# A change to a kernel

A Trainium2 kernel in Tile. Each change is traced through the code before it is run; then its result is given, and at the end why.

## The inputs

From the reference program:

~~~python
kernel_name = 'mk_prb_d1_jaxref_r8_d39e0a'
_drawn_inputs = setup_inputs
def setup_inputs(seed: int=0):
    np.random.seed(seed)
    _w = jnp.asarray
    def _L0_attn_setup():
        import jax, jax.numpy as jnp
        import numpy as np
        NUM_BUCKETS = 63
        def _rp_bucket(N):
            rel = jnp.arange(N)[None, :] - jnp.arange(N)[:, None]
            half = NUM_BUCKETS // 2
            return (jnp.clip(rel, -half, half) + half).astype(jnp.int32)
        key = jax.random.key(seed)
        ks = jax.random.split(key, 7)
        B, N, C, H = (4, 128, 128, 16)
        hd = C // H
        g = lambda k, shp, sc: jax.random.normal(k, shp, jnp.float32) * sc
        return {'x': g(ks[0], (B, N, C), 1.0), 'w_qkv': g(ks[1], (3 * C, C), C ** (-0.5)), 'w_proj': g(ks[2], (C, C), C ** (-0.5)), 'b_proj': jnp.zeros((C,), jnp.float32), 'rpe_q_table': g(ks[3], (H, hd, NUM_BUCKETS), 0.02), 'rpe_k_table': g(ks[4], (H, hd, NUM_BUCKETS), 0.02), 'rpe_v_table': g(ks[5], (H, NUM_BUCKETS, hd), 0.02)}
    _L0_attn_in = _L0_attn_setup()
    def _L0_ffn_setup():
        import jax, jax.numpy as jnp
        import numpy as np
        E = 64
        K = 6
        CAP = 64
        ROUTE_SCALE = 1.0
        key = jax.random.key(seed)
        ks = jax.random.split(key, 9)
        B, S, D, I = (2, 128, 128, 88)
        SI = 2 * I
        s = 0.02
        return {'x': jax.random.normal(ks[0], (B, S, D), jnp.float32), 'gate_w': jax.random.normal(ks[1], (E, D), jnp.float32) * s, 'gate_b': jnp.zeros((E,), jnp.float32), 'w1': jax.random.normal(ks[2], (E, I, D), jnp.float32) * s, 'w2': jax.random.normal(ks[3], (E, D, I), jnp.float32) * s, 'w3': jax.random.normal(ks[4], (E, I, D), jnp.float32) * s, 'ws1': jax.random.normal(ks[5], (SI, D), jnp.float32) * s, 'ws2': jax.random.normal(ks[6], (D, SI), jnp.float32) * s, 'ws3': jax.random.normal(ks[7], (SI, D), jnp.float32) * s}
    _L0_ffn_in = _L0_ffn_setup()
    _d = {'L0_attn_x': _L0_attn_in['x'], 'L0_attn_w_qkv': _L0_attn_in['w_qkv'], 'L0_attn_w_proj': _L0_attn_in['w_proj'], 'L0_attn_b_proj': _L0_attn_in['b_proj'], 'L0_attn_rpe_q_table': _L0_attn_in['rpe_q_table'], 'L0_attn_rpe_k_table': _L0_attn_in['rpe_k_table'], 'L0_attn_rpe_v_table': _L0_attn_in['rpe_v_table'], 'L0_ffn_gate_w': _L0_ffn_in['gate_w'], 'L0_ffn_gate_b': _L0_ffn_in['gate_b'], 'L0_ffn_w1': _L0_ffn_in['w1'], 'L0_ffn_w2': _L0_ffn_in['w2'], 'L0_ffn_w3': _L0_ffn_in['w3'], 'L0_ffn_ws1': _L0_ffn_in['ws1'], 'L0_ffn_ws2': _L0_ffn_in['ws2'], 'L0_ffn_ws3': _L0_ffn_in['ws3']}
    _x0 = _d['L0_attn_x']
    _d['L0_attn_x'] = jax.random.normal(jax.random.fold_in(jax.random.key(seed), 1), (4, 1024, 128), dtype=_x0.dtype)
    del _x0
    return _d
def setup_inputs(seed=0):
    import zlib
    import numpy as np
    out = dict(_drawn_inputs(seed))
    spreads = {'L0_attn_b_proj': (0.0, 0.367), 'L0_ffn_gate_b': (0.0, 0.8)}
    factors = {'L0_attn_rpe_q_table': 39.96,
     'L0_attn_rpe_k_table': 64.0,
     'L0_attn_rpe_v_table': 16.493,
     'L0_ffn_gate_w': 8.0,
     'L0_ffn_w1': 8.0,
     'L0_ffn_w2': 8.0,
     'L0_ffn_w3': 8.0,
     'L0_ffn_ws1': 8.0,
     'L0_ffn_ws2': 8.0,
     'L0_ffn_ws3': 8.0}
    for name, (base, spread) in spreads.items():
        noise = np.random.default_rng([zlib.crc32(name.encode()), seed]).standard_normal(out[name].shape)
        drawn = base * np.exp(spread * noise) if base else spread * noise
        out[name] = jnp.asarray(drawn.astype(out[name].dtype))
    for name, factor in factors.items():
        out[name] = (out[name] * factor).astype(out[name].dtype)
    return out
~~~

## The kernel

This version passes the check below.

~~~python
from contextlib import ExitStack
import numpy as np
import concourse.bass as bass
import concourse.tile as tile
from concourse import mybir
from concourse._compat import with_exitstack
F32 = mybir.dt.float32
I32 = mybir.dt.int32
AF = mybir.ActivationFunctionType
ALU = mybir.AluOpType
AX = mybir.AxisListType
P = 128
B, N, C = 4, 1024, 128
T = B * N
H, HD = 16, 8
PAD = 32
NP = N + 2 * PAD
SCALE = HD ** -0.5
EXT = 191
NEG = -1.0e30
E, TOPK, CAP, FI, SI = 64, 6, 64, 88, 176
UNITS = 16
SLOTS = 32
@with_exitstack
def attention_moe_kernel(ctx: ExitStack, tc: tile.TileContext, ins: dict, out: bass.AP):
    nc = tc.nc
    pe, act, dve, pool = nc.tensor, nc.scalar, nc.vector, nc.gpsimd
    ctx.enter_context(tc.manual_schedule(engines={mybir.EngineType.PE}))
    def mm(o, lhsT, rhs, start, stop=True):
        pe.matmul(o, lhsT, rhs, start=start, stop=stop, skip_group_check=True)
    def flip(o, in_, start):
        pe.matmul(o, in_, ident, start=start, stop=True, is_transpose=True, skip_group_check=True)
    cp = ctx.enter_context(tc.tile_pool(name="const", bufs=1))
    wk = ctx.enter_context(tc.tile_pool(name="work", bufs=2))
    ps2 = ctx.enter_context(tc.tile_pool(name="ps2", bufs=2, space=bass.MemoryType.PSUM))
    ps1 = ctx.enter_context(tc.tile_pool(name="ps1", bufs=3, space=bass.MemoryType.PSUM))
    pacc = ctx.enter_context(tc.tile_pool(name="acc", bufs=1, space=bass.MemoryType.PSUM))
    def psum(name):
        return ps2.tile([P, 2, 512], F32, tag="ps2", name=name)
    def bank(name):
        return ps1.tile([P, 512], F32, tag="ps1", name=name)
    def load(name, eng, src=None, shape=None, p=None):
        src = ins[name] if src is None else src
        t = (p or cp).tile(list(src.shape) if shape is None else shape, F32, tag=name, name=name)
        eng.dma_start(t, src)
        return t
    xacc = cp.tile([P, T // P, C], F32, name="xacc")
    x_t = ins["x"].rearrange("(n p) c -> p n c", p=P)
    for b in range(B):
        (nc.sync if b % 2 == 0 else nc.scalar).dma_start(xacc[:, 8 * b : 8 * b + 8, :], x_t[:, 8 * b : 8 * b + 8, :])
    ident = load("ident", nc.scalar)
    eps = cp.tile([P, 1], F32, name="eps")
    dve.memset(eps, 1e-5)
    mask_q = load("mask_q", nc.scalar)
    mask_k = load("mask_k", nc.scalar)
    mask_s = load("mask_s", nc.scalar)
    s_sel = load("s_sel", nc.scalar)
    scl_u = load("scl_u", nc.scalar)
    pat_u = load("pat_u", nc.scalar)
    pat_l = load("pat_l", nc.scalar)
    pat_k = load("pat_k", nc.scalar)
    wv = load("w_v", nc.sync)
    wp = load("w_proj", nc.sync)
    rv_ul = cp.tile([P, 2, 4, 36], F32, name="rv_ul")
    nc.sync.dma_start(rv_ul.rearrange("p a g r -> p (a g r)"), ins["rv_ul"].partition_broadcast(P))
    b_proj = cp.tile([P, C], F32, name="b_proj")
    nc.sync.dma_start(b_proj, ins["b_proj"].partition_broadcast(P))
    wq = cp.tile([P, 512], F32, name="wq")
    wkk = cp.tile([P, 512], F32, name="wkk")
    wqr = cp.tile([P, 1024], F32, name="wqr")
    wkr = cp.tile([P, 512], F32, name="wkr")
    with tc.tile_pool(name="setup", bufs=1) as sp:
        bm = load("head_mask", nc.sync, p=sp)
        tabs = load("tab_ends", nc.sync, p=sp)
        diff = sp.tile([P, 1], F32, name="diff")
        dve.tensor_sub(diff, tabs[:, 0:1], tabs[:, 1:2])
        for name, w_sb, w_rep, cols in (
            ("q", wq, wqr, ((9, tabs[:, 1:2]), (11, diff))),
            ("k", wkk, wkr, ((10, tabs[:, 2:3]), (12, tabs[:, 3:4]))),
        ):
            w_nat = load("w_" + name, nc.sync, p=sp)
            sel = load("sel_" + name, nc.scalar, p=sp)
            selv = sel.rearrange("p (h r) -> p h r", r=32)
            for r, s in cols:
                dve.tensor_scalar(selv[:, :, r], bm, s, SCALE, ALU.mult, ALU.mult)
            pw = psum("p_w" + name)
            mm(pw[:, 0, :], w_nat, sel, True)
            dve.tensor_copy(w_sb, pw[:, 0, :])
            rep = load("rep_" + name, nc.scalar, p=sp)
            for c in range(rep.shape[1] // 512):
                pw = psum(f"p_r{name}{c}")
                mm(pw[:, 0, :], w_nat, rep[:, 512 * c : 512 * c + 512], True)
                act.copy(w_rep[:, 512 * c : 512 * c + 512], pw[:, 0, :])
    xs_d = nc.dram_tensor("xs_rows", (T + 1, C + E), F32).ap()
    y_d = nc.dram_tensor("y_rows", (T + CAP, C), F32).ap()
    m_d = nc.dram_tensor("m_rows", (2, 4, N), F32).ap()
    s_d = nc.dram_tensor("s_rows", (2, 4, N), F32).ap()
    r_d = nc.dram_tensor("r_rows", (2, 4, N), F32).ap()
    def rows_of(d, b):
        return d[N * b : N * b + N, :].rearrange("(n p) c -> p n c", p=P)
    xnT = cp.tile([P, B, NP], F32, name="xnT")
    pool.memset(xnT[:, :, 0:PAD], 0.0)
    pool.memset(xnT[:, :, PAD + N : NP], 0.0)
    def layer_norm(b):
        mv = wk.tile([P, 8, 2], F32, tag="mv", name=f"mv{b}")
        for t in range(8):
            st = wk.tile([P, 6], F32, tag="st", name=f"st{b}_{t}", bufs=4)
            dve.bn_stats(st, xacc[:, 8 * b + t, :])
            dve.bn_aggr(mv[:, t, :], st)
        rstd = wk.tile([P, 8], F32, tag="rstd", name=f"rstd{b}")
        act.activation(rstd, mv[:, :, 1], AF.Sqrt, bias=eps)
        dve.reciprocal(rstd, rstd)
        px = psum(f"pxT{b}")
        xr = wk.tile([P, 8, C], F32, tag="et", name=f"xr{b}", bufs=4)
        for t in range(8):
            xn = xr[:, t, :]
            dve.tensor_scalar(xn, xacc[:, 8 * b + t, :], mv[:, t, 0:1], rstd[:, t : t + 1], ALU.subtract, ALU.mult)
            flip(px[:, t // 4, 128 * (t % 4) : 128 * (t % 4) + 128], xn, t % 4 == 0)
        xv = xacc[:, 8 * b : 8 * b + 8, :]
        pool.tensor_tensor(xv, xv, b_proj.unsqueeze(1).to_broadcast([P, 8, C]), ALU.add)
        nc.sync.dma_start(rows_of(xs_d, b)[:, :, 0:C], xr)
        act.copy(xnT[:, b, PAD : PAD + N], px.rearrange("p c i -> p (c i)"))
    gather_i = cp.tile([CAP, E], I32, name="gather_i")
    scatter_i = cp.tile([CAP, E], I32, name="scatter_i")
    def zero_rows():
        zero = wk.tile([P, 8, C], F32, tag="o", name="zero", bufs=1)
        pool.memset(zero, 0.0)
        nc.sync.dma_start(xs_d[T : T + 1, :], zero.rearrange("p n c -> p (n c)")[0:1, 0 : C + E])
        for b in range(B):
            nc.sync.dma_start(rows_of(y_d, b), zero)
        nc.sync.dma_start(y_d[T : T + CAP, :], zero[0:CAP, 0, :])
    def route(b, rp, key, gw, gb, back, tok_val, slot_c):
        pg = bank(f"pg{b}")
        for t in range(8):
            mm(pg[:, E * t : E * t + E], xnT[:, b, PAD + 128 * t : PAD + 128 * t + 128], gw, t == 0)
        lg = pg.rearrange("p (t e) -> p t e", e=E)
        sc = rp.tile([P, 8, E], F32, tag="sc", name=f"sc{b}")
        red = rp.tile([P, 2, 8], F32, tag="red", name=f"red{b}", bufs=2)
        dve.reduce_max(red[:, 0], lg, axis=AX.X)
        dve.tensor_tensor(sc, lg, red[:, 0].unsqueeze(2).to_broadcast([P, 8, E]), ALU.subtract)
        act.activation(sc, sc, AF.Exp)
        yield
        dve.tensor_reduce(red[:, 1], sc, axis=AX.X, op=ALU.add)
        dve.reciprocal(red[:, 1], red[:, 1])
        dve.tensor_tensor(sc, sc, red[:, 1].unsqueeze(2).to_broadcast([P, 8, E]), ALU.mult)
        nc.sync.dma_start(rows_of(xs_d, b)[:, :, C : C + E], sc)
        bi = rp.tile([P, 8, E], F32, tag="bi", name=f"bi{b}")
        mr = rp.tile([P, 8, E], F32, tag="mr", name=f"mr{b}")
        dve.tensor_tensor(bi, sc, gb.unsqueeze(1).to_broadcast([P, 8, E]), ALU.add)
        for k in range(TOPK):
            yield
            dve.reduce_max(red[:, 0], bi, axis=AX.X)
            dve.tensor_tensor(mr, bi, red[:, 0].unsqueeze(2).to_broadcast([P, 8, E]), ALU.is_equal)
            dve.tensor_tensor(mr, mr, back.unsqueeze(1).to_broadcast([P, 8, E]), ALU.mult)
            dve.reduce_max(red[:, 1], mr, axis=AX.X)
            dve.tensor_tensor(mr, mr, red[:, 1].unsqueeze(2).to_broadcast([P, 8, E]), ALU.is_equal)
            dve.scalar_tensor_tensor(bi, mr, NEG, bi, ALU.mult, ALU.add)
        yield
        dve.tensor_scalar(mr, bi, NEG / 2, None, ALU.is_lt)
        dve.tensor_tensor(mr, mr, tok_val[:, 8 * b : 8 * b + 8].unsqueeze(2).to_broadcast([P, 8, E]), ALU.mult)
        kr = slice(E * (b // 2), E * (b // 2) + E)
        pk = psum(f"pkey{b}")
        for t in range(8):
            mm(pk[kr, t // 4, 128 * (t % 4) : 128 * (t % 4) + 128], mr[:, t, :], ident, t % 4 == 0)
        act.copy(key[kr, N * (b % 2) : N * (b % 2) + N], pk[kr].rearrange("p c i -> p (c i)"))
        yield
    def slots(rp, key, slot_c):
        part = rp.tile([P, CAP], F32, name="part")
        both = rp.tile([E, 2, CAP], F32, name="both")
        first = rp.tile([E, CAP], F32, name="first")
        for k in range(CAP // 8):
            dve.max(part[:, 8 * k : 8 * k + 8], key)
            dve.match_replace(key, part[:, 8 * k : 8 * k + 8], key, 0.0)
            yield
        for k in range(2):
            nc.sync.dma_start(both[:, k, :], part[E * k : E * k + E, :])
        yield
        flat = both.rearrange("e k c -> e (k c)")
        for k in range(CAP // 8):
            dve.max(first[:, 8 * k : 8 * k + 8], flat)
            dve.match_replace(flat, first[:, 8 * k : 8 * k + 8], flat, 0.0)
        pf = bank("pfirst")
        mm(pf[0:CAP, 0:E], first, ident[0:E, 0:E], True)
        tok = rp.tile([CAP, E], F32, name="tok")
        miss = rp.tile([CAP, E], F32, name="miss")
        dve.tensor_scalar(tok, pf[0:CAP, 0:E], -1.0, float(T), ALU.mult, ALU.add)
        dve.tensor_scalar(miss, pf[0:CAP, 0:E], 0.0, slot_c, ALU.is_equal, ALU.mult)
        dve.tensor_copy(gather_i, tok)
        dve.tensor_tensor(miss, miss, tok, ALU.add)
        dve.tensor_copy(scatter_i, miss)
        yield
    def routing_setup(rp):
        gw = load("gate_w", nc.sync, p=rp)
        gb = rp.tile([P, E], F32, name="gb")
        nc.sync.dma_start(gb, ins["gate_b"].partition_broadcast(P))
        back = rp.tile([P, E], F32, name="back")
        nc.sync.dma_start(back, ins["back"].partition_broadcast(P))
        tok_val = load("tok_val", nc.sync, p=rp)
        slot_c = load("slot_c", nc.sync, p=rp)
        key = rp.tile([P, T // 2], F32, name="key")
        return key, gw, gb, back, tok_val, slot_c
    ws1 = load("ws1", nc.sync)
    ws3 = load("ws3", nc.sync)
    ws2 = load("ws2", nc.sync)
    def silu_mul(o, h1, h3):
        act.activation(o, h1, AF.Tanh, scale=0.5)
        dve.scalar_tensor_tensor(o, o, 1.0, h1, ALU.add, ALU.mult)
        dve.scalar_tensor_tensor(o, o, 0.5, h3, ALU.mult, ALU.mult)
    def load_experts(mp, q):
        es = slice(4 * q, 4 * q + 4)
        w1 = mp.tile([C, 4, FI], F32, tag="w1", name=f"w1_{q}")
        w3 = mp.tile([C, 4, FI], F32, tag="w3", name=f"w3_{q}")
        w2 = mp.tile([FI, 4, C], F32, tag="w2", name=f"w2_{q}")
        nc.sync.dma_start(w1, ins["w1"][:, es, :])
        nc.sync.dma_start(w3, ins["w3"][:, es, :])
        nc.sync.dma_start(w2, ins["w2"][:, es, :])
        xg = mp.tile([CAP, 4, C + E], F32, tag="xg", name=f"xg{q}")
        for e in range(4):
            pool.indirect_dma_start(
                out=xg[:, e, :], out_offset=None, in_=xs_d[:, :],
                in_offset=bass.IndirectOffsetOnAxis(ap=gather_i[:, 4 * q + e : 4 * q + e + 1], axis=0),
            )
        return w1, w3, w2, xg
    def experts(mp, q, w1, w3, w2, xg):
        px = bank(f"pxg{q}")
        for e in range(4):
            mm(px[:, CAP * e : CAP * e + CAP], xg[:, e, 0:C], ident[0:CAP, 0:CAP], e == 0)
        xgT = mp.tile([C, 4 * CAP], F32, tag="xgT", name=f"xgT{q}", bufs=1)
        dve.tensor_copy(xgT, px[:, 0 : 4 * CAP])
        yield
        ph = bank(f"ph{q}").rearrange("p (k x) -> p k x", k=2)
        for k, w in ((0, w1), (1, w3)):
            for e in range(4):
                mm(ph[0:FI, k, CAP * e : CAP * e + CAP], w[:, e, :], xgT[:, CAP * e : CAP * e + CAP], e == 0 and k == 0)
        hs = mp.tile([FI, 4 * CAP], F32, tag="hs", name=f"hs{q}", bufs=1)
        silu_mul(hs, ph[0:FI, 0, :], ph[0:FI, 1, :])
        yield
        py = bank(f"py{q}")
        yw = mp.tile([CAP, 4, C], F32, tag="yw", name=f"yw{q}", bufs=1)
        for e in range(4):
            mm(py[0:CAP, C * e : C * e + C], hs[:, CAP * e : CAP * e + CAP], w2[:, e, :], e == 0)
        x = C + 4 * q
        for e in range(4):
            dve.tensor_scalar_mul(yw[:, e, :], py[0:CAP, C * e : C * e + C], xg[:, e, x + e : x + e + 1])
        for e in range(4):
            pool.indirect_dma_start(
                out=y_d[:, :], out_offset=bass.IndirectOffsetOnAxis(ap=scatter_i[:, 4 * q + e : 4 * q + e + 1], axis=0),
                in_=yw[:, e, :], in_offset=None, compute_op=ALU.add,
            )
        yield
    def shared(mp, k):
        b, c = divmod(k, 2)
        xc = xnT[:, b, PAD + 512 * c : PAD + 512 * c + 512]
        zs = wk.tile([FI, 2, 512], F32, tag="zs", name=f"zs{k}", bufs=1)
        for f in range(2):
            pz = psum(f"pz{k}_{f}")
            for j, w in enumerate((ws1, ws3)):
                mm(pz[0:FI, j, :], w[:, FI * f : FI * f + FI], xc, True)
            silu_mul(zs[:, f, :], pz[0:FI, 0, :], pz[0:FI, 1, :])
            yield
        po = bank(f"pzo{k}")
        for t in range(4):
            for f in range(2):
                mm(po[:, C * t : C * t + C], zs[:, f, C * t : C * t + C], ws2[:, f, :], t == 0 and f == 0)
        xv = xacc[:, 8 * b + 4 * c : 8 * b + 4 * c + 4, :].rearrange("p n c -> p (n c)")
        dve.tensor_tensor(xv, xv, po, ALU.add)
        yield
    class Unit:
        pass
    def heads(p):
        return ((e, 2 * p + e) for e in range(2))
    def score_tables(hg):
        t1 = wk.tile([P, 2, 184], F32, tag="t1", name=f"t1_{hg}", bufs=1)
        t2 = wk.tile([P, 188], F32, tag="t2", name=f"t2_{hg}", bufs=1)
        for h in range(4):
            rk, rq = (bass.AP(ins[n].tensor, (4 * hg + h) * HD * EXT, [[EXT, HD], [1, EXT]]) for n in ("rk_ext", "rq_ext"))
            for r in range(8):
                o = 64 * (h % 2) + 8 * r
                nc.sync.dma_start(t1[o : o + 8, h // 2, :], rk[:, r : r + 184])
            for r in range(4):
                o = 32 * h + 8 * r
                nc.sync.dma_start(t2[o : o + 8, :], rq[:, r : r + 188])
        return t1, t2
    def value_table(hg):
        wt = wk.tile([P, 4, 512], F32, tag="wt", name=f"wt_{hg}", bufs=1)
        nc.sync.dma_start(wt, bass.AP(ins["rv_ext"].tensor, 4 * hg * EXT * HD, [[HD, P], [EXT * HD, 4], [1, 512]]))
        return wt
    one9 = cp.tile([P, 36], F32, name="one9")
    nc.scalar.dma_start(one9, ins["one9"].partition_broadcast(P))
    v0s = []
    for k in range(2):
        v0 = cp.tile([P, 2, 4, 32], F32, name=f"v0_{k}")
        pool.memset(v0, 0.0)
        v0s.append(v0)
    def project(u, U):
        hg, b = divmod(u, B)
        qu = wk.tile([P, N], F32, tag="qu", name=f"qu{u}")
        ql = wk.tile([P, N], F32, tag="ql", name=f"ql{u}")
        kf = wk.tile([P, NP], F32, tag="kf", name=f"kf{u}")
        qm = [wk.tile([P, N], F32, tag=f"qm{p}", name=f"qm{u}_{p}", bufs=1) for p in range(2)]
        km = wk.tile([P, NP], F32, tag="km", name=f"km{u}", bufs=1)
        for t in (kf, km):
            pool.memset(t[:, 0:PAD], 0.0)
            pool.memset(t[:, PAD + N : NP], 0.0)
        pv = [bank(f"pv{u}_{c}") for c in range(2)]
        wvg = wv[:, 36 * hg : 36 * hg + 36]
        windows = []
        for t in range(16):
            o = 36 * (t % 8)
            windows.append((pv[t // 8][:, o : o + 36], 64 * t, t % 8 == 0))
        for m in range(8):
            o = 288 + 36 * (m % 4)
            windows.append((pv[m // 4][:, o : o + 36], PAD + 128 * m, False))
        def rows(name, w, o, n_windows):
            p = psum(f"{name}{u}")
            for c in range(2):
                mm(p[:, c, :], w[:, o : o + 128], xnT[:, b, PAD + 512 * c : PAD + 512 * c + 512], True)
                for _ in range(n_windows // 2):
                    ov, k0, first = windows.pop(0)
                    mm(ov, xnT[:, b, k0 : k0 + 128], wvg, first)
            return lambda x: p.rearrange("p c (n x) -> p (c n) x", x=x)
        by = lambda t, x: t.rearrange("p (n x) -> p n x", x=x)
        bc = lambda m, n, x: m.unsqueeze(2).to_broadcast([P, n, x])
        pq = rows("pq", wq, 128 * hg, 4)
        dve.scalar_tensor_tensor(by(qu, 64), pq(64), scl_u, bc(pat_u, 16, 64), ALU.mult, ALU.add)
        dve.tensor_tensor(by(ql, 64), pq(64), bc(pat_l, 16, 64), ALU.add)
        pk = rows("pk", wkk, 128 * hg, 4)
        dve.tensor_tensor(by(kf[:, PAD : PAD + N], 32), pk(32), bc(pat_k, 32, 32), ALU.add)
        pk = rows("prk", wkr, 128 * hg, 4)
        dve.tensor_tensor(by(km[:, PAD : PAD + N], 4), pk(4), mask_k.unsqueeze(1).to_broadcast([P, 256, 4]), ALU.mult)
        for p in range(2):
            pq = rows(f"prq{p}", wqr, 256 * hg + 128 * p, 6)
            dve.tensor_tensor(by(qm[p], 8), pq(8), mask_q.unsqueeze(1).to_broadcast([P, 128, 8]), ALU.mult)
        vn = wk.tile([P, 16, 36], F32, tag="vn", name=f"vn{u}")
        vf = wk.tile([P, 2, 8, 36], F32, tag="vf", name=f"vf{u}")
        for c in range(2):
            dve.tensor_tensor(vn[:, 8 * c : 8 * c + 8], pv[c][:, 0:288].rearrange("p (n r) -> p n r", r=36),
                              one9.unsqueeze(1).to_broadcast([P, 8, 36]), ALU.add)
            far = pv[c][:, 288:432].rearrange("p (n r) -> p n r", r=36).unsqueeze(1).to_broadcast([P, 2, 4, 36])
            dve.tensor_tensor(vf[:, :, 4 * c : 4 * c + 4], far,
                              rv_ul[:, :, hg, :].unsqueeze(2).to_broadcast([P, 2, 4, 36]), ALU.add)
        v0 = v0s[u % 2]
        for a in range(2):
            pool.tensor_copy(v0[:, a, :, 0:9], vf[:, a, 0, :].rearrange("p (h r) -> p h r", r=9))
        U.qu, U.ql, U.kf, U.qm, U.km, U.vn, U.vf, U.v0 = qu, ql, kf, qm, km, vn, vf, v0
        U.mx = wk.tile([P, 3, 4, 8], F32, tag="mx", name=f"mx{u}")
        U.nt, U.kb = {}, {}
    def near_keys(u, U, tabs, p, gh):
        if gh == 0:
            U.kb[p] = wk.tile([P, 2, 8, P], F32, tag=f"kb{p}", name=f"kb{u}_{p}", bufs=1)
        pkb = psum(f"pkb{u}_{p}_{gh}")
        out = lambda e, par: pkb[64 * par : 64 * par + 64, e, :].rearrange("p (n w) -> p n w", w=64)
        for g16 in range(16):
            g = 16 * gh + g16
            for par in range(2):
                for e, h in heads(p):
                    r = slice(32 * h, 32 * h + 32)
                    kv = U.km[r, 64 * par : 64 * par + N].rearrange("p (n w) -> p n w", w=128)[:, :, 4 * g : 4 * g + 4]
                    mm(out(e, par)[:, :, 4 * g16 : 4 * g16 + 4], tabs[1][r, 124 - 4 * g : 188 - 4 * g], kv, g16 == 0)
        for n in range(8):
            for par in range(2):
                for e, h in heads(p):
                    r, i0 = slice(32 * h, 32 * h + HD), 128 * n + 64 * par
                    mm(out(e, par)[:, n, :], U.ql[r, i0 : i0 + 64], U.kf[r, i0 + 64 * gh : i0 + 64 * gh + 64], False)
        act.copy(U.kb[p][:, :, :, 64 * gh : 64 * gh + 64], pkb.rearrange("p e (n w) -> p e n w", w=64))
    def near_scores(u, U, tabs, p, c):
        pn = psum(f"pn{u}_{p}_{c}")
        for n4 in range(4):
            for e in range(2):
                flip(pn[:, e, 128 * n4 : 128 * n4 + 128], U.kb[p][:, e, 4 * c + n4, :], n4 == 0)
        tiles = lambda t: t.rearrange("p (t i) -> p t i", i=64)
        for g in range(8):
            for e in range(2):
                r = slice(64 * e, 64 * e + 64)
                mm(tiles(pn[:, e, :])[:, :, 8 * g : 8 * g + 8], tabs[0][r, p, 56 - 8 * g : 184 - 8 * g],
                   tiles(U.qm[p][r, 512 * c : 512 * c + 512])[:, :, 8 * g : 8 * g + 8], False)
        nt = wk.tile([P, 2, 512], F32, tag="nt", name=f"nt{u}_{p}_{c}", bufs=6)
        (act.copy if p else dve.tensor_copy)(nt, pn)
        if c == 0:
            pool.memset(nt[0:32, :, 0:64], NEG)
        else:
            pool.memset(nt[96:128, :, 448:512], NEG)
        U.nt[p, c] = nt
    def near_max(u, U, p, c):
        pt = psum(f"pt{u}_{p}_{c}")
        for n4 in range(4):
            for e in range(2):
                flip(pt[:, e, 128 * n4 : 128 * n4 + 128], U.nt[p, c][:, e, 128 * n4 : 128 * n4 + 128], True)
        dve.reduce_max(U.mx[:, 2, 2 * p : 2 * p + 2, 4 * c : 4 * c + 4],
                       pt.rearrange("p e (n w) -> p e n w", w=128), axis=AX.X)
    def far_max(u, U, n, p, half, wide):
        base, w = 128 * n, (N - 64) // 2
        parts = []
        for o, lhs, k0, k1 in ((0, U.ql, 0, base + 32), (base + 32, U.qu, base + 96, N)):
            s, t = max(o, half * w), min(o + k1 - k0, half * w + w)
            if s < t:
                parts.append((s - half * w, t - s, lhs, k0 + s - o))
        name = f"p1_{u}_{n}_{p}_{half}"
        both = psum(name) if wide else None
        p1 = [both[:, e, :] if wide else bank(f"{name}_{e}") for e in range(2)]
        def emit(o, width, lhs, k0):
            for e, h in heads(p):
                r = slice(32 * h, 32 * h + 32)
                mm(p1[e][:, o : o + width], lhs[r, base : base + 128], U.kf[r, PAD + k0 : PAD + k0 + width], True)
        def read():
            if wide:
                dve.reduce_max(U.mx[:, half, 2 * p : 2 * p + 2, n], both[:, :, 0:w], axis=AX.X)
                return
            for e, h in heads(p):
                dve.reduce_max(U.mx[:, half, h, n : n + 1], p1[e][:, 0:w], axis=AX.X)
        return [(x[1], lambda x=x: emit(*x)) for x in parts], read
    def max_rows(u, U):
        ng = wk.tile([P, 32], F32, tag="ng", name=f"ng{u}")
        dve.tensor_reduce(ng, U.mx.rearrange("p k h n -> p (h n) k"), axis=AX.X, op=ALU.max, negate=True)
        pm = bank(f"pm{u}")
        mm(pm[0:32, 0:128], ng, ident, True)
        ms = wk.tile([32, P], F32, tag="ms", name=f"ms{u}")
        act.copy(ms, pm[0:32, 0:128])
        d = m_d[u % 2]
        nc.sync.dma_start(d.rearrange("h (n i) -> (h n) i", i=P), ms)
        for q in (U.qu, U.ql):
            nc.sync.dma_start(q.rearrange("(h r) i -> h r i", r=32)[:, 8, :], d)
    def far_exp(u, U, c, m, p, slot):
        lo, hi = 512 * c, 512 * c + 512
        k0 = 128 * m
        parts = []
        for q, i0, i1 in ((U.qu, 0, k0 + 64), (U.ql, k0 + 64, N)):
            s, t = max(i0, lo), min(i1, hi)
            if s < t:
                parts.append((s, t, q))
        p2 = psum(f"p2_{u}_{c}_{m}_{p}")
        et = wk.tile([P, 2, 512], F32, tag="et", name=f"et{u}_{c}_{m}_{p}", bufs=4)
        def emit(s, t, q):
            for e, h in heads(p):
                r = slice(32 * h, 32 * h + 32)
                mm(p2[:, e, s - lo : t - lo], U.kf[r, PAD + k0 : PAD + k0 + 128], q[r, s:t], True)
        def read():
            act.activation(et, p2, AF.Exp)
            U.et[slot] = et
        return [(x[1] - x[0], lambda x=x: emit(*x)) for x in parts], read
    def far_values(u, U, c, m, et):
        lo, hi = 512 * c, 512 * c + 512
        k0 = 128 * m
        first = m == 0
        for a, i0, i1 in ((0, 0, k0 + 64), (1, k0 + 64, N)):
            s, t = max(i0, lo), min(i1, hi)
            if s >= t:
                continue
            for p in range(2):
                for e, h in heads(p):
                    v = U.v0[:, a, h, :] if m == 0 else U.vf[:, a, m, 9 * h : 9 * h + 9]
                    w = 32 if m == 0 else 9
                    mm(U.acc[32 * h : 32 * h + w, s - lo : t - lo], v, et[p][:, e, s - lo : t - lo], first)
            first = False
    def near_shift(u, U, c):
        for p in range(2):
            mb = wk.tile([P, 2, 512], F32, tag="mb", name=f"mb{u}_{p}_{c}", bufs=1)
            d = m_d[u % 2]
            nc.sync.dma_start(mb, bass.AP(d.tensor, (u % 2) * 4 * N + 2 * p * N + 512 * c, [[0, P], [N, 2], [1, 512]]))
            pool.tensor_tensor(U.nt[p, c], U.nt[p, c], mb, ALU.add)
    def near_exp(u, U, c):
        for p in range(2):
            act.activation(U.nt[p, c], U.nt[p, c], AF.Exp)
    def near_values(u, U, c, wt):
        pS = bank(f"pS{u}_{c}")
        for g in range(16):
            for h in range(4):
                en = U.nt[h // 2, c][:, h % 2, :].rearrange("p (t i) -> p t i", i=64)[:, :, 4 * g : 4 * g + 4]
                ov = pS[32 * h : 32 * h + 32, :].rearrange("p (t i) -> p t i", i=64)[:, :, 4 * g : 4 * g + 4]
                mm(ov, wt[:, h, 480 - 32 * g : 512 - 32 * g], en, g == 0)
        sm = wk.tile([P, 512], F32, tag="sm", name=f"sm{u}_{c}", bufs=1)
        dve.tensor_tensor(sm.rearrange("p (n r) -> p n r", r=4), pS.rearrange("p (n r) -> p n r", r=4),
                          mask_s.unsqueeze(1).to_broadcast([P, 128, 4]), ALU.mult)
        for t in range(8):
            for h in range(4):
                mm(U.acc[32 * h : 32 * h + 9, 64 * t : 64 * t + 64], U.vn[:, 8 * c + t, 9 * h : 9 * h + 9],
                   U.nt[h // 2, c][:, h % 2, 64 * t : 64 * t + 64], False)
        return sm
    def finish(u, U):
        hg, b = divmod(u, B)
        o, k = U.o, u % 2
        nc.sync.dma_start(s_d[k], o.rearrange("(h r) i -> h r i", r=32)[:, 8, :])
        rs = wk.tile([P, 32], F32, tag="rs", name=f"rs{u}")
        flat = lambda d: d.rearrange("h (q x) -> (h q) x", x=32)
        nc.sync.dma_start(rs, flat(s_d[k]))
        yield
        dve.reciprocal(rs, rs)
        nc.sync.dma_start(flat(r_d[k]), rs)
        rb = wk.tile([P, N], F32, tag="rb", name=f"rb{u}", bufs=1)
        nc.sync.dma_start(rb, bass.AP(r_d.tensor, k * 4 * N, [[N, 4], [0, 32], [1, N]]))
        yield
        pool.tensor_tensor(o, o, rb, ALU.mult)
        yield
        pp = psum(f"pp{u}")
        for t in range(8):
            mm(pp[:, t // 4, 128 * (t % 4) : 128 * (t % 4) + 128], o[:, 128 * t : 128 * t + 128], wp[:, hg, :], t % 4 == 0)
        xv = xacc[:, 8 * b : 8 * b + 8, :].rearrange("p n c -> p (n c)")
        dve.tensor_tensor(xv, xv, pp.rearrange("p c i -> p (c i)"), ALU.add)
        yield
    route_ctx = ExitStack()
    rp = route_ctx.enter_context(tc.tile_pool(name="route", bufs=1))
    layer_norm(0)
    routing = routing_setup(rp)
    units = [Unit() for _ in range(UNITS)]
    tabs, wts = {0: score_tables(0)}, {}
    mp = None
    loaded = {}
    def side(u):
        if u < 0:
            zero_rows()
            for b in range(1, B):
                layer_norm(b)
                yield
        elif u < 4:
            yield from route(u, rp, *routing)
            if u == 3:
                yield from slots(rp, routing[0], routing[5])
        k = u - 5
        if 3 < u < 12:
            for q in (2 * k + 2, 2 * k + 3):
                loaded[q] = load_experts(mp, q)
        if 0 <= k < 8:
            for q in (2 * k, 2 * k + 1):
                yield from experts(mp, q, *loaded.pop(q))
            yield from shared(mp, k)
    def woven(*lists):
        done, at = [0] * len(lists), [0] * len(lists)
        while True:
            left = [j for j in range(len(lists)) if at[j] < len(lists[j])]
            if not left:
                return
            j = min(left, key=lambda j: done[j])
            width, emit = lists[j][at[j]]
            emit()
            done[j] += width
            at[j] += 1
    plan = {1: "a00", 3: "a01", 5: "a10", 7: "a11", 9: "b00", 11: "b10", 13: "c00", 15: "c10",
            19: "b01", 21: "b11", 23: "c01", 25: "c11", 0: "f", 6: "f", 10: "f", 14: "f"}
    def period(u):
        U = units[u] if u >= 0 else None
        V = units[u + 1] if u + 1 < UNITS else None
        far = [(n, half, p) for n in range(8) for half in range(2) for p in range(2)]
        done = finish(u - 1, units[u - 1]) if u > 0 else iter(())
        other = side(u)
        if U:
            U.et = {}
        def values(j):
            c, m = divmod(j, 8)
            if m == 0:
                U.acc = pacc.tile([P, 512], F32, tag="acc", name=f"acc{u}_{c}")
            far_values(u, U, c, m, (U.et.pop(2 * j), U.et.pop(2 * j + 1)))
        def leave(c, sm):
            mm(U.acc, s_sel, sm, False)
            if c == 0:
                U.o = wk.tile([P, N], F32, tag="o", name=f"o{u}", bufs=1)
            act.copy(U.o[:, 512 * c : 512 * c + 512], U.acc)
        for k in range(SLOTS):
            lists, reads = [], []
            if U:
                c, m, p = k // 16, (k // 2) % 8, k % 2
                x, r = far_exp(u, U, c, m, p, k)
                lists.append(x)
                reads.append(r)
            if V and (U or k % 2 == 0):
                for n, half, p in far[k : k + 1] if U else far[k : k + 2]:
                    x, r = far_max(u + 1, V, n, 1 - p, half, not U and p == 0)
                    lists.append(x)
                    reads.append(r)
            woven(*lists)
            for r in reads:
                r()
            step = plan.get(k)
            if step is None:
                next(other, None)
            elif step == "f":
                next(done, None)
            elif V:
                p, c = int(step[1]), int(step[2])
                if step[0] == "c":
                    near_max(u + 1, V, p, c)
                else:
                    {"a": near_keys, "b": near_scores}[step[0]](u + 1, V, tabs[(u + 1) // B], p, c)
            if U:
                if k in (1, 6):
                    near_shift(u, U, k // 6)
                if k in (12, 27):
                    near_exp(u, U, k // 27)
                if k % 2 == 1 and k > 2:
                    values((k - 3) // 2)
                if k == 17:
                    sm = near_values(u, U, 0, wts[u // B])
                if k == 18:
                    leave(0, sm)
        for _ in other:
            pass
        if U:
            sm = near_values(u, U, 1, wts[u // B])
            values(15)
            leave(1, sm)
        if V:
            max_rows(u + 1, V)
        if u + 2 < UNITS:
            project(u + 2, units[u + 2])
            if (u + 2) % B == 0:
                tabs[(u + 2) // B] = score_tables((u + 2) // B)
        if V and (u + 1) % B == 0:
            wts[(u + 1) // B] = value_table((u + 1) // B)
    project(0, units[0])
    for u in range(-1, UNITS):
        period(u)
        if u == 3:
            route_ctx.close()
            mp = ctx.enter_context(tc.tile_pool(name="moe", bufs=2))
    for _ in finish(UNITS - 1, units[UNITS - 1]):
        pass
    for b in range(B):
        xv = xacc[:, 8 * b : 8 * b + 8, :]
        y = wk.tile([P, 8, C], F32, tag="et", name=f"y{b}", bufs=4)
        nc.sync.dma_start(y, rows_of(y_d, b))
        pool.tensor_tensor(xv, xv, y, ALU.add)
        nc.sync.dma_start(rows_of(out, b), xv)
def constants():
    f = np.float32
    p = np.arange(P)
    d = {"ident": np.eye(P, dtype=f)}
    h8, d8 = p // HD, p % HD
    sel = np.zeros((P, 512), f)
    sel[p, 32 * h8 + d8] = 1.0
    d["sel_k"] = sel
    d["sel_q"] = sel * f(SCALE)
    d["head_mask"] = (h8[:, None] == np.arange(H)[None, :]).astype(f)
    col = lambda n: np.arange(H * n)[None, :]
    rep = lambda n: ((col(n) // n == h8[:, None]) & (col(n) % 8 == d8[:, None])).astype(f)
    d["rep_k"] = rep(32)
    d["rep_q"] = rep(64) * f(SCALE)
    res = lambda n: (np.arange(n)[None, :] == n - 1 - (h8 % n)[:, None]).astype(f)
    d["mask_q"] = res(8)
    d["mask_k"] = res(4) * f(SCALE)
    d["mask_s"] = res(4)
    d["s_sel"] = ((p[:, None] // 32 == p[None, :] // 32) & (d8[:, None] == p[None, :] % 32)).astype(f)
    r = p % 32
    d["scl_u"] = (r != 11).astype(f)[:, None]
    r = r[:, None]
    tile_of = np.where(r - 13 == np.arange(16)[None, :], f(NEG), f(0.0))
    d["pat_u"] = ((r == 10) + tile_of).astype(f)
    d["pat_l"] = ((r == 12) + tile_of).astype(f)
    o = np.arange(32)[None, :] - (2 * (r - 13) - 1)
    d["pat_k"] = (np.isin(r, (8, 9, 11)) | ((r >= 13) & (r < 29) & (o >= 0) & (o < 4))).astype(f)
    d["tok_val"] = (T - (P * np.arange(T // P)[None, :] + p[:, None])).astype(f)
    d["one9"] = (np.arange(36) % 9 == 8).astype(f)
    d["back"] = E - np.arange(E, dtype=f)
    d["slot_c"] = np.arange(CAP, dtype=f)[:, None]
    return d
def layouts(a):
    d = {}
    d["x"] = a["L0_attn_x"].reshape(T, C)
    w = a["L0_attn_w_qkv"]
    d["w_q"], d["w_k"] = w[0:C], w[C : 2 * C]
    d["w_v"] = np.pad(w[2 * C :].T.reshape(C, H, HD), ((0, 0), (0, 0), (0, 1))).reshape(C, H * 9)
    wp = a["L0_attn_w_proj"].T.reshape(4, 4, HD, C)
    d["w_proj"] = np.pad(wp, ((0, 0), (0, 0), (0, 24), (0, 0))).reshape(4, P, C).transpose(1, 0, 2)
    d["b_proj"] = a["L0_attn_b_proj"]
    rq, rk, rv = (a[f"L0_attn_rpe_{n}_table"] for n in "qkv")
    d["tab_ends"] = np.stack([rk[:, :, 0], rk[:, :, 62], rq[:, :, 0], rq[:, :, 62]], -1).reshape(P, 4)
    ext = (EXT - 63) // 2
    d["rk_ext"] = np.pad(rk, ((0, 0), (0, 0), (ext, ext)), mode="edge")
    d["rq_ext"] = np.pad(rq, ((0, 0), (0, 0), (ext, ext)), mode="edge")
    d["rv_ext"] = np.pad(rv, ((0, 0), (ext, ext), (0, 0)), mode="edge")
    rv9 = np.pad(rv, ((0, 0), (0, 0), (0, 1)), constant_values=1.0)
    d["gate_w"], d["gate_b"] = a["L0_ffn_gate_w"].T, a["L0_ffn_gate_b"]
    for n in ("w1", "w2", "w3"):
        d[n] = a["L0_ffn_" + n].transpose(2, 0, 1)
    d["ws1"], d["ws3"] = a["L0_ffn_ws1"].T, a["L0_ffn_ws3"].T
    d["ws2"] = a["L0_ffn_ws2"].T.reshape(2, FI, C).transpose(1, 0, 2)
    d["rv_ul"] = np.stack([rv9[:, 62], rv9[:, 0]]).reshape(288)
    return d
def kernel(**inputs):
    import concourse.bacc as bacc
    from concourse.bass_utils import run_bass_kernel_spmd
    nc = bacc.Bacc("TRN2", target_bir_lowering=False, num_devices=1)
    arrays, ins = {}, {}
    for name, v in {**layouts(inputs), **constants()}.items():
        v = np.ascontiguousarray(v)
        arrays["in_" + name] = v
        ins[name] = nc.dram_tensor("in_" + name, v.shape, mybir.dt.from_np(v.dtype), kind="ExternalInput").ap()
    out = nc.dram_tensor("out_0", (T, C), F32, kind="ExternalOutput").ap()
    with tile.TileContext(nc) as tc:
        attention_moe_kernel(tc, ins, out)
    r = run_bass_kernel_spmd(nc, [arrays], core_ids=[0])
    return r.results[0]["out_0"].reshape(B, N, C)
~~~

## The check

Each version is built for the chip and then run in the instruction-level simulator with its race detector on. The run must end, and the outputs must be finite and agree with the reference within bounds. A version can fail by a data race, a semaphore race, a deadlock, NaN or inf, wrong values, a read of memory that it has not written, or a refusal by the build. The simulator fills memory that was never written with NaN and refuses most reads of bytes that still belong to an earlier tile. Tile gives a tile its slot at its first write; tiles of one tag take their slots in the order in which the code first writes them, while other ready work may be reordered; a deadlock over slots is found when the kernel is built. The race detector takes semaphore waits and drains, with what follows from them, as order. Queue order serves between TensorE's matmuls and transposes, except in the row-tile case below; on another engine it does not order a compute instruction's write after an earlier compute instruction's read, whatever the distance. It also counts as data races, when nothing orders them, two engines on one PSUM bank and 32-partition quadrant, reads included; two matmuls from different row tiles of one tiling mode into one bank and quadrant; and two Pool instructions in which different Q7 cores both read or both write the same 16 partitions, the cores being counted from each operand's start partition. A wait on an engine's compute instruction covers its earlier compute instructions. Most reads of SBUF or PSUM bytes last written under another tensor's name are refused, padding included.

## Change 1, to the kernel above

~~~diff
--- before.py
+++ after.py
@@ -25,7 +25,8 @@
 def attention_moe_kernel(ctx: ExitStack, tc: tile.TileContext, ins: dict, out: bass.AP):
     nc = tc.nc
     pe, act, dve, pool = nc.tensor, nc.scalar, nc.vector, nc.gpsimd
-    ctx.enter_context(tc.manual_schedule(engines={mybir.EngineType.PE}))
+    et = mybir.EngineType
+    ctx.enter_context(tc.manual_schedule(engines={et.PE, et.Activation, et.DVE, et.Pool}))
     def mm(o, lhsT, rhs, start, stop=True):
         pe.matmul(o, lhsT, rhs, start=start, stop=stop, skip_group_check=True)
     def flip(o, in_, start):
~~~

### Trace

1. The single hunk alters two places.
   - The new local `et = mybir.EngineType` touches no buffer.
   - `manual_schedule(engines={...})` grows from PE alone to PE, Activation, DVE and Pool. No tile, tag, bank, shape or index changes. SP stays free.

2. Name check. `far_exp` binds its own local `et`, and `far_values` has a parameter `et`; neither reads the outer name. `ident` and the other closures are untouched. This point closes.

3. The consequence of the hunk is that ACT, DVE and Pool now issue in written order. For every rotating tag the question becomes: does the first write of a new tile stand, in code order, ahead of the last access of the tile whose slot it takes? If so, that engine's head waits, and everything behind it waits too.

4. Tag `et`, 4 slots. Slot k=3 writes the fourth tile, then `values(0)` reads tiles 0 and 1. k=4 and k=5 take those slots. The middle k=17 runs `values(7)`, reading 14 and 15, before 18. At the end `values(15)` reads 30 and 31. `values((k - 3) // 2)` closes this one.

5. Tag `nt`, 6 slots. Four belong to U and V adds two at k=9 and k=11, making six. V's third comes at k=19, after `near_values(u, U, 0, ...)` at k=17 has read U's two c=0 tiles. This fits.

6. Tag `o`, 1 slot. `finish` advances at k=0, 6, 10 and 14, the last holding the `pp` matmuls; the next `o` is first written by `leave(0, sm)` at k=18. Tag `acc`: `leave` at 18 copies it out, and `values(8)` at 19 opens the next. Both are in order.

7. PSUM tags. `far_exp` takes one `ps2`, and beside it `far_max` takes two of three `ps1` banks; `r()` reads them before any step. `route`, `experts` and `shared` read each bank before their `yield`. `project` holds `pv` in two banks and uses `ps2` one at a time. No inversion here.

8. Tags of pool `moe`, `bufs=2`. `side(u)` for u=4 loads q=0,1, filling both `xg` slots. For u=5, k=0, the loop `for q in (2 * k + 2, 2 * k + 3): loaded[q] = load_experts(mp, q)` runs first, for q=2,3, and only then `yield from experts(mp, q, *loaded.pop(q))` for q=0,1. So the first writes of `xg2` and `xg3` stand ahead of the last reads of `xg0` and `xg1`. The `xg` writes are `pool.indirect_dma_start`, now held in Pool order. The weight loads are on SP, which may be reordered.

9. Can Pool wait through this without a cycle? `next(other)` runs at slots outside `plan`, the first of them 2, 4, 8, 12, 16, 17. In period 5:
   - slot 2: gathers for q=2 and q=3, then experts(0) part 1
   - slot 4: part 2
   - slot 8: part 3, whose `tensor_scalar_mul(yw..., xg...)` is the last read of `xg0`, followed by the scatters
   - slots 12, 16, 17: experts(1) parts 1 to 3

   The q=2 gather alone might survive: up to slot 8, PE and DVE need only Pool work written before slot 2. `near_shift` at k=6 feeds `near_exp` at 27.

10. The q=3 gather needs `xg1`'s slot, last read by DVE in experts(1) part 3 at slot 17. Pool is stopped at slot 2 until then. Behind it in Pool order are experts(0)'s scatters (slot 8), `pool.memset(nt[0:32, :, 0:64], NEG)` (slot 9) and `pool.tensor_tensor(o, o, rb, ALU.mult)` (slot 10).
    - `near_max` at slot 13 flips `U.nt[p, c]` on PE and needs that memset, and PE order puts it ahead of experts(1) parts 2 and 3. The cycle is: Pool gather q=3, DVE read of `xg1`, PE `py1` matmuls, PE flips at slot 13, Pool memset, Pool gather q=3.
    - Second cycle: `yw` has `bufs=1`. The write of `yw1` waits for experts(0)'s scatters, which are behind the q=3 gather.
    - Third: at slot 14 the `pp` matmuls read `o` after the Pool multiply.

11. With PE alone held in order, Pool could run the memset and the scatters ahead of the waiting gather. That freedom is what the hunk removes, so the counts agree with the earlier version passing.

12. Remaining places. `kb`, `qm`, `km`, `t1`, `t2` and `wt` are rewritten after the period's last use. Pool `route` closes after period 3, before `moe` opens. Written values do not change.

13. Weighing: step 10 is a certain cycle among held queues over a slot, met in period 5 and independent of timing. It arises while slots are allotted, so the build should report it before any simulation. No competing fault was found.

Verdict before the run: it deadlocks (chance of passing: 3 in 100).

### Result

The version deadlocked.

~~~text
DeadlockException: Deadlock detected!
Tile t2_2_11609 (needed by I-11618, InstDMACopy from kernel.py::283) is waiting for a slot of tag 't2' of pool 'work' (bufs=1); all of that tag's slots are held by t2_1_5622.
Tile t1_2_11608 (needed by I-11610, InstDMACopy from kernel.py::280) is waiting for a slot of tag 't1' of pool 'work' (bufs=1); all of that tag's slots are held by t1_1_5621.
Tile wt_2_13175 (needed by I-13176, InstDMACopy from kernel.py::287) is waiting for a slot of tag 'wt' of pool 'work' (bufs=1); all of that tag's slots are held by wt_1_7158.
Tile mb5_1_1_9060 (needed by I-9061, InstDMACopy from kernel.py::460) is waiting for a slot of tag 'mb' of pool 'work' (bufs=1); all of that tag's slots are held by mb5_0_1_9057.
Tile w1_3_8744 (needed by I-8747, InstDMACopy from kernel.py::215) is waiting for a slot of tag 'w1' of pool 'moe' (bufs=2); all of that tag's slots are held by w1_1_7334, w1_2_8725.
Tile w3_3_8745 (needed by I-8748, InstDMACopy from kernel.py::216) is waiting for a slot of tag 'w3' of pool 'moe' (bufs=2); all of that tag's slots are held by w3_1_7335, w3_2_8726.
Tile w2_3_8746 (needed by I-8749, InstDMACopy from kernel.py::217) is waiting for a slot of tag 'w2' of pool 'moe' (bufs=2); all of that tag's slots are held by w2_1_7336, w2_2_8727.
Tile xg3_8750 (needed by I-8753, InstDMACopy from kernel.py::220) is waiting for a slot of tag 'xg' of pool 'moe' (bufs=2); all of that tag's slots are held by xg1_7340, xg2_8731.
If the tiles on a line above must be live at the same time, raise bufs= for their tag or give some of them another tag.
  line 688, in kernel: with tile.TileContext(nc) as tc:
~~~

## Trying a fix

Step 10 found this. `xg3_8750` is the q=3 gather; its tag `xg` (`bufs=2`) is held by `xg1_7340` and `xg2_8731`. `w1_3_8744`, `w3_3_8745` and `w2_3_8746` share that inversion on free SP. The `mb`, `t1`, `t2` and `wt` lines are consistent with work stalled behind it.

~~~diff
--- before.py
+++ after.py
@@ -518,10 +518,12 @@
                 yield from slots(rp, routing[0], routing[5])
         k = u - 5
-        if 3 < u < 12:
-            for q in (2 * k + 2, 2 * k + 3):
+        if u == 4:
+            for q in range(2):
                 loaded[q] = load_experts(mp, q)
         if 0 <= k < 8:
             for q in (2 * k, 2 * k + 1):
                 yield from experts(mp, q, *loaded.pop(q))
+                if k < 7:
+                    loaded[q + 2] = load_experts(mp, q + 2)
             yield from shared(mp, k)
     def woven(*lists):
~~~

Each load of q + 2 now follows the last reads of q, so two slots suffice and all four queues stay held. Period 4 loads 0 and 1; k=0 to 6 load 2 to 15, sixteen in all. Space is unchanged. A recount of the other rotating tags finds each first write after the last access of the tile it replaces. The remaining risk is a fault hidden behind the deadlock, such as a race between newly adjacent Pool instructions. Chance of passing: 88 in 100.

The patched version passed the check.

The pass confirms that the inverted load order was what stopped the build and that no second fault stood behind it; the patched version was not run on a chip. The patch cures the fault and keeps all four queues held. Its price is an added order: the gathers for q + 2 now stand behind the scatters of q on Pool, though two slots already tied them to the reads of q. The code shows no other place to mend.

## Why change 1 failed

The deciding rule comes from the code and the check: in a held queue, a tile's first write must not precede the slot holder's last access when that access depends on later work of the same queue. In the starting kernel, Pool's freedom to reorder protected these lines. The message names waiting tiles and instructions but no cycle between engines; the link between PE and Pool is read from the code.

On a chip. The build stops while the instructions are being ordered, so no program exists and nothing reaches a chip.

The trace in hindsight. The forecast was right. Step 8 found the inverted order of gathers and reads, and step 10 decided the case by following the gather for q=3 to the memset, the flips of slot 13 and the read at slot 17.

The result settles the "might survive" of step 9: the tile of q=2 holds a slot, so `xg0` was released first. The stuck `mb` tile of period 5 fits Pool stopping before slot 6.

The second and third cycles of step 10 follow from the code but are not named by the message. Both have the same cause, and the patched version has neither.

To carry over. When a change puts further engines in written order, check for each rotating tag whether a new tile's first write is written ahead of the last access of the tile whose slot it needs. If it is, follow whether that access stands behind the waiting write or depends, through any engine, on anything queued behind it.
